# A change to a kernel

A Trainium2 kernel in Tile. Each change is traced through the code before it is run; then its result is given, and at the end why.

## The inputs

From the reference program:

~~~python
kernel_name = 'mk_conv_preact_d4_conv_nchw96_5e53a9'
~~~

The reference program's inputs, by name, type and shape:

~~~text
x: float32 [8, 96, 64, 64]
L0_conv_in_proj_w: float32 [384, 96]
L0_conv_conv_w: float32 [192, 1, 4]
L0_conv_conv_b: float32 [192]
L0_conv_x_proj_w: float32 [38, 192]
L0_conv_dt_proj_w: float32 [192, 6]
L0_conv_dt_proj_b: float32 [192]
L0_conv_A_log: float32 [192, 16]
L0_conv_D: float32 [192]
L0_conv_out_proj_w: float32 [96, 192]
L1_conv_w1: float32 [2, 4, 24, 24]
L1_conv_b1: float32 [2, 4, 24]
L1_conv_proj_w: float32 [96, 96]
L1_conv_proj_b: float32 [96]
L1_conv_bn_gamma: float32 [96]
L1_conv_bn_beta: float32 [96]
L2_conv_in_proj_w: float32 [384, 96]
L2_conv_off1_w: float32 [192, 192, 3, 3]
L2_conv_off1_b: float32 [192]
L2_conv_bn_gamma: float32 [192]
L2_conv_bn_beta: float32 [192]
L2_conv_bn_mean: float32 [192]
L2_conv_bn_var: float32 [192]
L2_conv_off2_w: float32 [2, 192, 1, 1]
L2_conv_x_proj_weight: float32 [4, 38, 192]
L2_conv_dt_projs_weight: float32 [4, 192, 6]
L2_conv_dt_projs_bias: float32 [4, 192]
L2_conv_A_logs: float32 [768, 16]
L2_conv_Ds: float32 [768]
L2_conv_ln_gamma: float32 [192]
L2_conv_ln_beta: float32 [192]
L2_conv_out_proj_w: float32 [96, 192]
L3_conv_weight: float32 [96, 96, 3, 3]
L3_conv_bias: float32 [96]
L3_conv_offset_w: float32 [18, 96, 3, 3]
L3_conv_offset_b: float32 [18]
L3_conv_mask_w: float32 [9, 96, 3, 3]
L3_conv_mask_b: float32 [9]
~~~

## The kernel

This version passes the check below. Parts that the changes do not touch are left out, as marked.

~~~python
import math
from contextlib import ExitStack
import numpy as np
import concourse.bass as bass
import concourse.tile as tile
from concourse import mybir
F32 = mybir.dt.float32
BF16 = mybir.dt.bfloat16
I32 = mybir.dt.int32
AF = mybir.ActivationFunctionType
ALU = mybir.AluOpType
PSUM = bass.MemoryType.PSUM
DRAM = bass.MemoryType.DRAM
NB = 8
CH = 96
IH = IW = 64
NP = IH * IW
NW = 512
NC = NP // NW
DI = 192
# ... lines 21 to 24 left out
GC2 = 32
HS2 = 4
# ... lines 27 to 34 left out
class Names:
    def __init__(self):
        self.n = 0
    def __call__(self, pool, shape, tag, dtype=F32, **kw):
        self.n += 1
        return pool.tile(list(shape), dtype, tag=tag, name=f"{tag}_{self.n}", **kw)
new = Names()
def shape_constants():
# ... lines 43 to 45 left out
    f["k_mean"] = np.full((HD, HD), 1.0 / DI)
# ... lines 47 to 51 left out
    f["k_rep"] = sel.reshape(LR, 2, 2, 128)
    f["k_one"] = (np.arange(LR) == RK)[:, None]
    red = np.zeros((128, 176))
    for d in range(GC):
        red[d * HS : (d + 1) * HS, 80 + d] = 1.0
# ... lines 57 to 63 stand in the diff
    f["k_fh"] = np.kron(np.eye(2), np.concatenate([c, -s], 1))
    f["k_fw"] = np.concatenate(
        [
            np.concatenate([c[:, :KF], -s[:, :KF]], 1),
            np.concatenate([s[:, :KF], c[:, :KF]], 1),
# ... lines 69 to 82 left out
    f["k_posy"] = (pix // IW)[:, :, None] - 1 + (tap // 3)[None, None, :]
    f["k_posx"] = (pix % IW)[:, :, None] - 1 + (tap % 3)[None, None, :]
# ... lines 85 to 87 left out
def lay_out(i):
# ... lines 89 to 101 left out
    for k in range(4):
        at = slice(24 * k, 24 * k + 24)
# ... lines 104 to 110 left out
    d["l2_wx"] = halves(i[p + "in_proj_w"][:DI])
    d["l2_off1"] = halves(i[p + "off1_w"].transpose(1, 2, 3, 0).reshape(DI, KT, DI))
# ... lines 113 to 121 left out
    d["l2_off2"] = halves(i[p + "off2_w"][:, :, 0, 0].T)
    d["l2_xp"] = halves(i[p + "x_proj_weight"].transpose(2, 0, 1))
    d["l2_dt"] = np.concatenate(
        [i[p + "dt_projs_weight"].transpose(2, 0, 1), i[p + "dt_projs_bias"][None]], 0
    )
# ... lines 127 to 133 stand in the diff
    d["l2_wout"] = halves(i[p + "out_proj_w"].T)
    p = "L3_conv_"
    om = np.concatenate([i[p + "offset_w"], i[p + "mask_w"]], 0)
    d["l3_om"] = om.transpose(1, 2, 3, 0).reshape(CH, KT, 3 * KT)
    d["l3_omb"] = np.concatenate([i[p + "offset_b"], i[p + "mask_b"]], 0)[:, None]
# ... lines 139 to 144 left out
class Shared:
    def __init__(self, ctx, tc, ins):
# ... lines 147 to 149 left out
        self.ident = self.load("k_ident")
# ... lines 151 to 162 left out
    def stats_tile(self, layer):
        return new(self.pool, [CH, NB, 2], f"stats{layer}")
    def rsqrt(self, out, var, pool, tag):
        n = var.shape[1]
        ve = new(pool, [CH, n], f"{tag}_ve")
        self.nc.vector.tensor_scalar(ve, var, EPS, None, ALU.add)
        self.nc.gpsimd.tensor_tensor(
            out, ve, self.mhalf[:CH, :].to_broadcast([CH, n]), ALU.pow
        )
    def group_stats(self, out, bns, pool, psum, tag):
        nc = self.nc
        mv = new(pool, [CH, 2], "gs_mv")
        nc.vector.bn_aggr(mv, bns)
# ... lines 176 to 179 left out
        nc.vector.tensor_tensor(d, mv[:, 0:1], out[:, 0:1], ALU.subtract)
        v = new(pool, [CH, 1], "gs_v")
        nc.vector.scalar_tensor_tensor(v, d, d, mv[:, 1:2], ALU.mult, ALU.add)
# ... lines 183 to 185 left out
    def image_stats(self, out, img, pool, psum, tag):
        bns = new(pool, [CH, NC, 6], "im_bns")
        for c in range(NC):
            self.nc.vector.bn_stats(bns[:, c, :], img[:, c * NW : (c + 1) * NW])
        self.group_stats(out, bns, pool, psum, tag)
    def normalise(self, out, img, st):
        self.nc.vector.tensor_scalar(
            out, img, st[:, 0:1], st[:, 1:2], ALU.subtract, ALU.mult
        )
LOG_EXP = "natural_log_exp_and_others"
EXP_TANH = "exp_and_others"
# ... lines 197 to 203 stand in the diff
    def __init__(self, S):
        self.S, self.plan = S, {}
    def at(self, t, what, run):
        self.plan.setdefault(t, {}).setdefault(what, []).append(run)
    def side(self, t, what):
        for run in self.plan.get(t, {}).get(what, ()):
            run()
    def run(self, order):
        with self.S.tc.manual_schedule():
            for t in range(min(self.plan), max(self.plan) + 1):
                for what in order:
                    self.side(t, what)
# ... lines 216 to 218 left out
class Slots(Plan):
    def __init__(self, S, consts, pool, psd, red, gc, ahead, spread):
        super().__init__(S)
        self.pool, self.psd, self.gc, self.ahead, self.spread = pool, psd, gc, ahead, spread
        self.red = S.load(red, consts)
        self.consts = consts
        self.minus = new(consts, [128, 1], "minus")
        S.nc.vector.memset(self.minus, -1.0)
# ... lines 227 to 229 left out
    def negative_exp(self, name):
        a = self.S.load(name, self.consts)
        flat = a.rearrange("p k g -> p (k g)") if len(a.shape) == 3 else a
        self.S.nc.scalar.activation(flat, flat, AF.Exp)
        self.S.nc.vector.tensor_scalar(flat, flat, -1.0, -1e-20, ALU.mult, ALU.min)
        return a
    def run(self):
        ts = list(self.plan) + [t + d for t in self.groups for d in (-self.ahead, 1)]
        with self.S.tc.manual_schedule():
            for t in range(min(ts), max(ts) + 1):
                self.slot(t)
    def slot(self, t):
        nc, G = self.S.nc, self.groups.get
        g = G(t + self.ahead)
        if g and g.part:
            g.dd = G(t + self.ahead - 1).dd
        elif g:
            g.dd = new(self.pool, [128, 2, NW], "dd", bufs=self.spread)
# ... lines 248 to 284 left out
        for engine in ("dve", "sp", "end"):
            self.side(t, engine)
    def total(self, g):
        y, first, last = g.y()
# ... lines 289 to 296 left out
    def steps(self, T, out, f, pre, u, reset):
        nc, S, st = self.S.nc, self.S, {}
        def first(h):
            def pe():
                st["p"] = pre(h)
            def act():
                if h == 0:
                    st["e"] = new(f, [HD, 2, NW], "sp_e")
                    st["m"] = new(f, [HD, 2, NW], "sp_m")
                nc.scalar.activation(st["e"][:, h, :], st["p"], AF.Abs)
                nc.scalar.activation(st["m"][:, h, :], st["p"], AF.Relu)
            self.at(T - 20 + h, "pe", pe)
            self.at(T - 19 + h, "first", act)
        first(0)
        first(1)
        def exp():
            nc.scalar.activation(st["e"], st["e"], AF.Exp, scale=-1.0)
# ... lines 314 to 319 left out
        def less():
            nc.scalar.activation(st["w"], st["w"], AF.Identity, bias=self.minus[:HD])
        for n, run in enumerate((exp, one, ln, less)):
            self.at(T - 18 + n, "act", run)
        def add():
            nc.gpsimd.tensor_tensor(st["m"], st["m"], st["s"], ALU.add)
        def lost():
            nc.gpsimd.tensor_tensor(st["w"], st["w"], st["e"], ALU.subtract)
        def delta():
            out["d"] = new(f, [HD, 2, 2, NW], "delta", bufs=2)
            nc.gpsimd.tensor_tensor(out["d"][:, :, 0, :], st["m"], st["w"], ALU.subtract)
        def delta_u():
            d = out["d"]
            for uv, dv, ov in u(d[:, :, 0, :], d[:, :, 1, :]):
                nc.gpsimd.tensor_tensor(ov, dv, uv, ALU.mult)
# ... lines 335 to 337 left out
        for n, run in enumerate((add, lost, delta, delta_u)):
            self.at(T - 15 + 2 * n, "pool", run)
class WideSlots(Slots):
    def run(self):
        ts = list(self.plan) + [t + d for t in self.groups for d in (-self.ahead, 4)]
        with self.S.tc.manual_schedule():
            for t in range(min(ts), max(ts) + 1):
                self.slot(t)
    def slot(self, t):
        nc, G = self.S.nc, self.groups.get
        g = G(t + self.ahead)
        if g and g.part:
# ... lines 350 to 376 stand in the diff
        self.side(t, "pe")
        g = G(t - 4)
        if g and g.late:
            self.total(g)
        self.side(t, "act")
# ... lines 382 to 391 stand in the diff
        if g and g.late:
            nc.gpsimd.tensor_tensor(g.dbu, g.h, g.c(), ALU.mult)
        g = G(t - 1)
        if g and not g.late:
            nc.vector.tensor_tensor(g.dbu, g.h, g.c(), ALU.mult)
        for engine in ("dve", "sp", "end"):
            self.side(t, engine)
class GroupStats:
    def __init__(self, S, slots, t, out, bns, pool, psum, tag, nm=None):
        nc, st = S.nc, {}
        def aggregate():
            st["mv"] = mv = new(pool, [CH, 2], "gs_mv")
            nc.vector.bn_aggr(mv, bns())
# ... lines 405 to 409 left out
        def spread():
            mv = st["mv"]
            nc.scalar.copy(out[:, 0:1], st["ps"][:CH, 0:1])
            st["d"] = d = new(pool, [CH, 1], "gs_d")
            nc.scalar.activation(d, mv[:, 0:1], AF.Square, bias=out[:, 0:1], scale=-1.0)
        def variance():
            st["ps"] = new(psum, [128, NW], tag)
            for n, v in enumerate((st["mv"][:, 1:2], st["d"])):
# ... lines 418 to 421 left out
        def root():
            nc.gpsimd.tensor_tensor(out[:, 1:2], st["ve"], S.mhalf[:CH], ALU.pow)
            if nm is not None:
                nc.gpsimd.tensor_tensor(nm, out[:, 0:1], out[:, 1:2], ALU.mult)
        def minus():
            nc.scalar.activation(nm, nm, AF.Copy, scale=-1.0)
        for n, engine, run in (
            (0, "dve", aggregate), (1, "pe", mean), (2, "first", spread), (2, "pe", variance),
            (3, "first", more), (3, "pool", root), (4, "act", minus),
        ):
            if run is not minus or nm is not None:
                slots.at(t + n, engine, run)
# ... lines 434 to 439 left out
def layer0(S, src, dst, st_in, st_out, images):
    tc, nc = S.tc, S.nc
    with ExitStack() as ctx:
        cp = ctx.enter_context(tc.tile_pool(name="l0c", bufs=1))
        fp = ctx.enter_context(tc.tile_pool(name="l0f", bufs=1))
# ... lines 445 to 448 left out
        psa = ctx.enter_context(tc.tile_pool(name="l0p", bufs=1, space=PSUM))
# ... lines 450 to 462 left out
        sl = Slots(S, cp, wp, psd, "k_red", GC, AHEAD, AHEAD + 1)
# ... lines 464 to 466 left out
        def image(b, B0):
# ... lines 468 to 477 left out
            def stats(c):
                def run():
                    nc.vector.bn_stats(
                        im["bns"][:, c, :], im["xn"][:, 3 + c * NW : 3 + (c + 1) * NW]
                    )
# ... lines 483 to 485 left out
                def run():
                    x = im["xn"][:, 3 + c * NW : 3 + (c + 1) * NW]
                    nc.scalar.activation(
                        x, x, AF.Identity, bias=im["nm"], scale=st_in[:, b, 1:2]
                    )
# ... lines 491 to 502 left out
        def chunk(im, b, c, T):
# ... lines 504 to 518 left out
                def run():
                    ch["ps"] = new(psa, [128, NW], "ps_a")
                    nc.tensor.matmul(
                        ch["ps"][:HD, :],
                        win[:, DI + h * HD : DI + (h + 1) * HD],
                        im["xn"][:, at + 3 : at + 3 + NW],
                        start=True,
                        stop=True,
                    )
                return run
            def raw(n):
                def run():
                    if n == 0:
                        ch["raw"] = new(fp, [HD, 4, NW], "raw")
                    nc.scalar.activation(
                        ch["raw"][:, n, :],
                        ch["ps"][:HD, :],
                        AF.Identity,
                        bias=convb[:, n : n + 1] if n < 2 else 0.0,
                    )
# ... lines 539 to 576 left out
                def pe():
                    ch["ps"] = ps = new(psa, [128, NW], "ps_a")
                    nc.tensor.matmul(ps, rep[:, what, s, :], ch["low"], start=True, stop=True)
                def act():
                    if s == 0:
                        ch[name] = new(fp, [128, 2, NW], f"{name}rep", bufs=2)
                    nc.scalar.copy(ch[name][:, s, :], ch["ps"])
# ... lines 584 to 589 left out
            def scan_of(n):
                def scan(i, out, da, dbu):
                    nc.vector.tensor_tensor_scan(
                        out, da, dbu, carry[:, n + i : n + i + 1] if c else 0.0, ALU.mult, ALU.add
                    )
                return scan
            def keep(t, n):
                def run():
                    for i, h in enumerate(sl.groups[t].h):
                        nc.scalar.copy(carry[:, n + i : n + i + 1], h[:, NW - 1 : NW])
                return run
            def y_of(h, g):
                def run():
                    if g == 0:
                        ch["y", h] = new(psy, [128, NW], "ps_y")
                    return ch["y", h][:HD, :], g == 0, g == NG - 1
                return run
            def skip(h):
                def run():
                    if h == 0:
                        ch["yg"] = new(fp, [HD, 2, NW], "yg", bufs=2)
                    nc.vector.scalar_tensor_tensor(
                        ch["yg"][:, h, :], ch["ug"][:, h, :], dcol[:, h : h + 1],
                        ch["y", h][:HD, :], ALU.mult, ALU.add,
                    )
# ... lines 615 to 634 left out
                def run():
                    if h == 0:
                        ch["po"] = new(psk, [128, NW], "ps_k")
                    nc.tensor.matmul(
                        ch["po"][:CH, :], wout[:, h, :], ch["yg"][:, h, :], start=h == 0, stop=h == 1
                    )
                return run
            def add():
                nc.vector.tensor_tensor(ch["xo"], ch["po"][:CH, :], ch["xo"], ALU.add)
                nc.vector.bn_stats(im["obns"][:, c, :], ch["xo"])
            def store():
# ... lines 646 to 661 left out
def layer1(S, src, mid, dst, st_in, st_out, images, finish, between):
    tc, nc = S.tc, S.nc
    with ExitStack() as ctx:
        cp = ctx.enter_context(tc.tile_pool(name="l1c", bufs=1))
# ... lines 666 to 677 left out
        bns = new(cp, [CH, len(images) * NC, 6], "bns")
        kept = {}
        with ctx1:
# ... lines 681 to 687 left out
            def down(im, q):
# ... lines 689 to 710 left out
            def along(im, k0):
# ... lines 712 to 720 left out
                nc.scalar.activation(
# ... lines 722 to 724 left out
                    scale=st_in[:, im["b"], 1:2],
# ... lines 726 to 798 left out
            def store(im):
# ... lines 800 to 805 left out
            def stats(im):
# ... lines 807 to 872 left out
class Finish:
# ... lines 874 to 882 left out
    def store(self, b, at, x):
        self.nc.sync.dma_start(self.dst[b][:, at], x)
ORDER = (0, 2, 1, 3)
PER = 12 * len(ORDER)
BLK = 2 * DI // 128
def weights2(S, cp):
    tc, nc = S.tc, S.nc
    with tc.tile_pool(name="l2s", bufs=4, space=PSUM) as psa:
# ... lines 891 to 920 left out
        with tc.tile_pool(name="l2t", bufs=1, side="right") as tp:
# ... lines 922 to 931 left out
            for n in range(4):
# ... lines 933 to 938 left out
                nc.scalar.copy(flat[:, at], ps[:CH, :432])
# ... lines 940 to 950 left out
            for k in range(4):
# ... lines 952 to 961 left out
                nc.tensor.matmul(ps[:CH, :DI], low, dtw[:RK, k, :], start=True, stop=True)
                nc.vector.tensor_copy(wd[:CH, m, :], ps[:CH, :DI])
# ... lines 964 to 968 left out
def layer2(S, src, dst, st_in, st_out, images, cp, W, ready, finish):
    tc, nc = S.tc, S.nc
    with ExitStack() as ctx:
        psd = ctx.enter_context(tc.tile_pool(name="l2q", bufs=3, space=PSUM))
        psy = ctx.enter_context(tc.tile_pool(name="l2y", bufs=1, space=PSUM))
        psa = ctx.enter_context(tc.tile_pool(name="l2p", bufs=1, space=PSUM))
# ... lines 975 to 979 left out
        )
        fp = ctx.enter_context(tc.tile_pool(name="l2f", bufs=1, reuse_waits="tile"))
        wp = ctx.enter_context(tc.tile_pool(name="l2w", bufs=1, reuse_waits="tile"))
        dp = ctx.enter_context(tc.tile_pool(name="l2d", bufs=2, space=DRAM))
# ... lines 984 to 989 stand in the diff
        def shift(b):
            nc.vector.scalar_tensor_tensor(
                nm[b], st_in[:, b, 0:1], -1.0, st_in[:, b, 1:2], ALU.mult, ALU.mult
            )
# ... lines 994 to 996 left out
        for k in range(3):
            t = new(cp, [CH, 10, IW + 2], f"pad{k}")
            nc.gpsimd.memset(t, 0.0)
            pads.append(t)
        for k in range(2):
            t = new(cp, [CH + 1, NW], f"xs{k}")
            nc.gpsimd.memset(t[CH : CH + 1], 1.0)
            samples.append(t)
        def patches(v, k):
            return v[:, 4 * k : 4 * k + 4, :].rearrange("p h (n w) -> p n h w", w=4)
        def turned(v):
            return v.rearrange("p (n h w) -> p n w h", h=4, w=4)
        def front(ch, b, pad, xs, c, B):
            lo, hi = int(c == 0), 10 - int(c == NC - 1)
            def load():
                ch["x"] = new(fp, [128, 10 * IW], "xl")[:CH]
                r = 8 * c - 1
                nc.sync.dma_start(
                    ch["x"][:, : (hi - lo) * IW], src[b][:, (r + lo) * IW : (r + hi) * IW]
                )
            def normal():
                nc.scalar.activation(
                    pad[:, lo:hi, 1 : IW + 1],
                    ch["x"][:, : (hi - lo) * IW].rearrange("p (h w) -> p h w", w=IW),
                    AF.Identity,
                    bias=nm[b],
                    scale=st_in[:, b, 1:2],
                )
            def border():
                r = 0 if c == 0 else 9
                nc.gpsimd.memset(pad[:, r, :], 0.0)
            sl.at(B - 100, "sp", load)
            sl.at(B - 89, "act", normal)
            if c in (0, NC - 1):
                sl.at(B - 89, "pool", border)
# ... lines 1032 to 1046 left out
                def run():
                    if m == 0:
                        ch["t"] = new(fp, [HD, 2, NW], "off")
                    nc.scalar.activation(
                        ch["t"][:, m, :], ch["pk"][:HD, :], AF.Identity,
                        bias=sh[:, m : m + 1], scale=sc[:, m : m + 1],
                    )
# ... lines 1054 to 1057 left out
            ):
                k = 0
                for t, taps in slots:
                    sl.at(B + t, "pe", conv(m, k, k + taps))
                    k += taps
                sl.at(B + last, "first", conv_out(m))
# ... lines 1064 to 1066 left out
            sl.at(B - 58, "act", gelu)
            def offset(a):
                def pe():
                    ch["pa"] = new(psa, [128, NW], "ps_a")
                    for h in range(2):
                        nc.tensor.matmul(
                            ch["pa"][:CH, :],
                            off2[:, h, a : a + 1].to_broadcast([HD, CH]),
                            ch["t"][:, h, :],
                            start=h == 0,
                            stop=h == 1,
                        )
                def act():
                    if a == 0:
                        ch["f"] = new(fp, [CH, 2, NW], "fr")
                    nc.scalar.copy(ch["f"][:, a, :], ch["pa"][:CH, :])
                sl.at(B - 56 + a, "pe", pe)
                sl.at(B - 55 + a, "first", act)
# ... lines 1085 to 1088 left out
            def place():
                f = ch["f"]
                nc.scalar.activation(f, f, AF.Identity, bias=sl.half[:CH], scale=0.5)
                nc.scalar.preload_act_table_set(LOG_EXP)
            sl.at(B - 54, "act", tanh)
            sl.at(B - 53, "act", place)
            v = pad[:, 1:10, :]
            fx = lambda: ch["f"][:, 1].rearrange("p (h w) -> p h w", h=8)
            fy = lambda: ch["f"][:, 0].rearrange("p (h w) -> p h w", h=8)
            def lines():
                ch["dx"] = new(fp, [CH, 9, IW], "bl_d")
                nc.gpsimd.tensor_tensor(
                    ch["dx"], v[:, :, 2 : IW + 2], v[:, :, 1 : IW + 1], ALU.subtract
                )
            def part(name, r):
                def run():
# ... lines 1105 to 1132 stand in the diff
                    nc.tensor.matmul(
                        ch["pa"],
                        wuu.rearrange("c m o -> c (m o)")[:, j * 128 : (j + 1) * 128],
                        xs[:CH],
                        start=True,
                        stop=True,
                    )
                def act():
                    if j == 0:
                        ch["u"] = new(fp, [128, BLK, NW], "u")
                    nc.scalar.copy(ch["u"][:, j, :], ch["pa"])
                sl.at(B - 32 + j, "pe", pe)
                sl.at(B - 31 + j, "first", act)
            for j in range(BLK):
                inner(j)
            def both():
                ch["pa"] = new(psa, [128, NW], "ps_a")
                for o in range(2):
                    nc.tensor.matmul(
                        ch["pa"], bc_w[:, o].rearrange("c m s -> c (m s)"),
                        turned(xs[:CH]) if o else xs[:CH], start=o == 0, stop=o == 1,
                    )
            def both_out():
                ch["bc"] = new(fp, [128, 10 * IW], "xl")[:, :NW]
                nc.scalar.copy(ch["bc"], ch["pa"])
# ... lines 1158 to 1181 stand in the diff
                def pe():
                    ch["pa"] = new(psa, [128, NW], "ps_a")
                    for k in range(2):
                        nc.tensor.matmul(
                            ch["pa"][:HD, k * 256 : (k + 1) * 256],
                            win[:, DI + m * HD : DI + (m + 1) * HD],
                            patches(x, k),
                            start=True,
                            stop=True,
                        )
                def act():
                    if m == 0:
                        ch["z"] = new(fp, [HD, 2, NW], "z")
                    nc.scalar.copy(ch["z"][:, m, :], ch["pa"][:HD, :])
                sl.at(T + 3 * m, "pe", pe)
                sl.at(T + 1 + 3 * m, "first", act)
# ... lines 1198 to 1203 left out
        def pair(ch, xs, n, T):
            st, pr = {}, {}
            def first(j):
                def pe():
                    st["p"] = new(psa, [128, NW], "ps_a")
                    at = n * 2 * DI + j * 128
                    nc.tensor.matmul(
                        st["p"],
                        wd.rearrange("c m o -> c (m o)")[:, at : at + 128],
                        turned(xs) if n else xs,
# ... lines 1214 to 1216 left out
                def act():
                    if j == 0:
                        st["e"] = new(fp, [128, BLK, NW], "sp_e")
                        pr["d"] = new(fp, [128, BLK, 2, NW], "delta", bufs=2)
                    nc.scalar.activation(st["e"][:, j, :], st["p"], AF.Abs)
                    nc.scalar.activation(pr["d"][:, j, 0, :], st["p"], AF.Relu)
                sl.at(T - 29 + j, "pe", pe)
                sl.at(T - 28 + j, "first", act)
            def exp():
                nc.scalar.activation(st["e"], st["e"], AF.Exp, scale=-1.0)
            def one():
                st["w"] = new(fp, [128, BLK, NW], "sp_w")
                nc.scalar.activation(st["w"], st["e"], AF.Identity, bias=S.one)
            def ln():
                st["s"] = new(fp, [128, BLK, NW], "sp_s")
                nc.scalar.activation(st["s"], st["w"], AF.Ln)
            def less():
                nc.scalar.activation(st["w"], st["w"], AF.Identity, bias=sl.minus)
            for m, run in enumerate((exp, one, ln, less)):
                sl.at(T - 25 + m, "act", run)
            def block(j):
                e, w, s = (lambda k=k: st[k][:, j, :] for k in "ews")
                d = lambda: pr["d"][:, j, 0, :]
                def add():
                    nc.gpsimd.tensor_tensor(d(), d(), s(), ALU.add)
                def lost():
                    nc.gpsimd.tensor_tensor(w(), w(), e(), ALU.subtract)
                def delta():
                    nc.gpsimd.tensor_tensor(d(), d(), w(), ALU.subtract)
                def delta_u():
                    d, du, u = pr["d"][:, j, 0, :], pr["d"][:, j, 1, :], ch["u"][:, j, :]
                    split = lambda v: v.rearrange("p (n w h) -> p n w h", h=4, w=4)
                    if n:
                        nc.gpsimd.tensor_tensor(split(du), split(d), turned(u), ALU.mult)
                    else:
                        nc.gpsimd.tensor_tensor(du, d, u, ALU.mult)
                def edges():
                    v = pr["d"][:, j, 0, :].rearrange("p (n l) -> p n l", l=16)
                    edge = min(max(DI - j * 128, 0), 128)
                    for lo, hi, at in ((0, edge, 0), (edge, 128, 15)):
                        if lo < hi:
# ... lines 1258 to 1309 stand in the diff
            def spread(name, what, t):
                def run():
                    dr[name] = new(fp, [128, 4, NW], f"{name}rep{(n // 2 + n) % 2}")
                    at = n * 2 * NS + what * NS
                    nc.sync.dma_start(
# ... lines 1315 to 1322 stand in the diff
            spread("c", 1, T + (1 if n % 2 else -5))
            def scan(out, da, dbu):
                way = slice(None, None, -1 if k // 2 else 1)
                nc.vector.tensor_tensor_scan(
                    out[:, way], da[:, way], dbu[:, way], 0.0, ALU.mult, ALU.add
                )
            def y_of(h, e):
                def run():
                    if e == 0:
                        ch["y", h] = new(psy, [128, NW], "ps_y")
                        if n < 2:
                            nc.tensor.matmul(
                                ch["y", h][:HD, :], wds[:, h * HD : (h + 1) * HD], xs[:CH],
                                start=True, stop=False,
                            )
                    return ch["y", h][:HD, :], n >= 2 and e == 0, n < 2 and e == 11
                return run
            def steps_of(h, g):
# ... lines 1341 to 1355 stand in the diff
                    at = 4 * (3 * h + g) + 2 * part
                    sl.groups[T + 12 * h + e] = Group(
                        n=g, a=acol[:, k, at : at + 2], steps=steps_of(h, g), part=part,
# ... lines 1359 to 1365 stand in the diff
                def run():
                    if h == 0:
                        ch["yy"] = new(fp, [HD, 2, NW], "yy")
                    nc.scalar.copy(ch["yy"][:, h, :], turned(ch["y", h][:HD, :]))
                return run
            def columns(h):
                def pe():
                    nc.tensor.matmul(
                        ch["y", h][:HD, :], S.ident[:HD, :HD], ch["yy"][:, h, :],
                        start=False, stop=True,
                    )
                def act():
                    nc.scalar.copy(
                        ch["yy"][:, h, :].rearrange("p (n h w) -> p n h w", h=4, w=4),
                        ch["y", h][:HD, :].rearrange("p (n w h) -> p n h w", w=4, h=4),
                    )
                sl.at(B + 37 + 12 * h, "pe", pe)
                sl.at(B + 37 + 12 * h, "act", act)
            def centred(m):
                def pe():
                    ch["pk"] = new(psa, [128, NW], "ps_a")
                    for h in range(2):
                        nc.tensor.matmul(
                            ch["pk"][:HD, :], centre[:, int(h != m), :], ch["yy"][:, h, :],
                            start=h == 0, stop=h == 1,
                        )
                def act():
                    if m == 0:
                        ch["yc"] = new(fp, [HD, 2, NW], "yc")
                        ch["sq"] = new(fp, [HD, 2, NW], "off")
                    nc.scalar.copy(ch["yc"][:, m, :], ch["pk"][:HD, :])
                    nc.scalar.activation(ch["sq"][:, m, :], ch["pk"][:HD, :], AF.Square)
                sl.at(B + 51 + m, "pe", pe)
                sl.at(B + 52 + m, "first", act)
            def variance():
                ch["pk"] = new(psa, [128, NW], "ps_a")
# ... lines 1402 to 1405 left out
            def root():
                p = ch["pk"][:HD, :]
                nc.scalar.activation(p, p, AF.Ln, bias=S.eps[:HD])
                nc.scalar.activation(p, p, AF.Exp, scale=-0.5)
            def scaled():
                m = ch["pk"][:HD, :].unsqueeze(1).to_broadcast([HD, 2, NW])
                nc.vector.tensor_tensor(ch["yc"], ch["yc"], m, ALU.mult)
            def gated(h):
                y = ch["yc"][:, h, :]
                nc.gpsimd.tensor_tensor(y, y, ch["z"][:, h, :], ALU.mult)
            def residual():
                xo = new(fp, [128, 10 * IW], "xl")[:CH, :NW]
                ch["xo"] = xo.rearrange("c (h w) -> c h w", w=IW)
# ... lines 1419 to 1421 left out
            def out(n):
                if n == 0:
                    ch["pk"] = new(psa, [128, NW], "ps_a")
# ... lines 1425 to 1429 left out
            def plus():
                for k in range(2):
                    nc.tensor.matmul(
                        ch["pk"][:CH, k * 256 : (k + 1) * 256], S.ident[:CH, :CH],
                        patches(ch["xo"], k), start=False, stop=k == 1,
                    )
            def sum_out():
                for k in range(2):
                    nc.scalar.copy(
                        patches(ch["xo"], k),
# ... lines 1440 to 1443 left out
            def stats():
                nc.vector.bn_stats(im["bns"][:, c, :], ch["xo"].rearrange("c h w -> c (h w)"))
            def store():
# ... lines 1447 to 1449 left out
            sl.at(B + 13, "act", rows(0))
            sl.at(B + 25, "act", rows(1))
            for h in range(2):
                columns(h)
                centred(h)
                sl.at(B + 62 + h, "pool", lambda h=h: gated(h))
                sl.at(B + 77 + h, "pe", lambda h=h: out(h))
# ... lines 1457 to 1463 stand in the diff
                GroupStats(S, sl, B + 93, st_out[:, b, :], lambda: im["bns"], fp, psa, "ps_a")
        rest = [(n, b, q) for n, b in enumerate(images[ready:]) for q in range(4)]
        late_bns = [new(fp, [CH, NC, 6], f"lbns{n}") for n in range(len(images) - ready)]
        def piece(n, b, q, m, T0, T):
            p, at = {}, slice(q * 1024, q * 1024 + 1024)
            def load():
                p["y"] = new(wp, [128, 1024], "dbu", bufs=8)
                if m < SPREAD2:
                    p["x"] = new(wp, [128, 1024], "dd", bufs=SPREAD2)
# ... lines 1473 to 1478 left out
            def add():
                y, x = p["y"][:CH], p["x"][:CH]
                nc.vector.tensor_tensor(x, x, y, ALU.add)
                for k in range(2):
                    nc.vector.bn_stats(late_bns[n][:, 2 * q + k, :], x[:, k * NW : (k + 1) * NW])
            sl.at(T0, "sp", load)
            sl.at(T, "act", gelu)
            sl.at(T, "dve", add)
            sl.at(T + 1, "sp", lambda: finish.store(b, at, p["x"][:CH]))
        def tables():
            nc.scalar.preload_act_table_set(LOG_EXP)
        for k, (T0, T) in enumerate(((-92, -62), (-60, -48), (-46, -13))):
            for m, r in enumerate(rest[5 * k : 5 * k + 5 + (k == 2)]):
                piece(*r, m, T0, T)
            if rest:
                sl.at(T, "act", tables)
        for n, b in enumerate(images[ready:]):
            GroupStats(
                S, sl, 48 * n - 3, st_in[:, b, :], lambda n=n: late_bns[n], fp, psa, "ps_a", nm[b]
            )
        for n, b in enumerate(images):
            im = {"bns": new(fp, [CH, NC, 6], f"bns{n % 2}")}
            for c in range(NC):
                i, ch = NC * n + c, {}
                B, pad, xs = PER * i, pads[i % 3], samples[i % 2]
                front(ch, b, pad, xs, c, B)
                for m, k in enumerate(ORDER):
                    T = B + 24 * (m // 2)
                    if m % 2 == 0:
                        pr = pair(ch, xs, m // 2, T)
                    direction(ch, pr, xs, k, m, T)
                gates(ch, pad, B + 50)
                end(ch, im, b, c, B)
        sl.run()
def layer3(S, src, table, dst, st_in, images):
    tc, nc = S.tc, S.nc
    NT = NP // 128
    with ExitStack() as ctx:
        cp = ctx.enter_context(tc.tile_pool(name="l3c", bufs=1))
# ... lines 1518 to 1521 left out
        psa = ctx.enter_context(tc.tile_pool(name="l3p", bufs=1, space=PSUM))
# ... lines 1523 to 1533 left out
        nm = {b: new(cp, [CH, 1], f"nm3_{b}") for b in images}
        for b in images:
            nc.vector.scalar_tensor_tensor(
                nm[b], st_in[:, b, 0:1], -1.0, st_in[:, b, 1:2], ALU.mult, ALU.mult
            )
        xpad = new(cp, [CH, IH + 2, IW + 2], "xpad")
# ... lines 1540 to 1542 left out
        nc.gpsimd.memset(xpad[:, 1 : IH + 1, IW + 1 : IW + 2], 0.0)
        plan = Plan(S)
        def image(b, P, n):
            im = {}
            start = P - (60, 27, 42, 46, 50)[min(n, 4)]
            def load(c):
                def sp():
                    im["x", c] = x = new(wp, [CH, NW], "xl3", bufs=6)
                    nc.sync.dma_start(x, src[b][:, c * NW : (c + 1) * NW])
                def act():
                    x = im["x", c]
                    nc.scalar.activation(
                        x, x, AF.Identity, bias=nm[b], scale=st_in[:, b, 1:2]
                    )
                    nc.scalar.copy(
                        xpad[:, 1 + 8 * c : 9 + 8 * c, 1 : IW + 1],
                        x.rearrange("p (h w) -> p h w", h=8),
                    )
                plan.at(start + (c if n != 1 else 0), "sp", sp)
                plan.at(start + (4 + c if n != 1 else 1 + c), "act", act)
            def turn(c):
                def pe():
                    im["ps"] = ps = new(psu, [128, NW], "ps_u")
                    for j in range(4):
                        nc.tensor.transpose(
                            ps[:, j * CH : (j + 1) * CH],
                            im["x", c][:, j * 128 : (j + 1) * 128],
                            S.ident[:CH, :CH],
                        )
                def act():
                    if c == 0:
                        im["xt"] = new(mp, [128, NT, CH], "xt")
                    nc.scalar.copy(
                        im["xt"][:, 4 * c : 4 * c + 4, :].rearrange("p t c -> p (t c)"),
                        im["ps"][:, : 4 * CH],
                    )
                plan.at(start + (6 + c if n != 1 else 2 + c), "pe", pe)
                plan.at(start + (7 + c if n != 1 else 3 + c), "first", act)
# ... lines 1581 to 1640 left out
            def part(i0, i1):
# ... lines 1642 to 1645 left out
                def axis(a):
# ... lines 1647 to 1649 left out
                        vec.tensor_tensor(p(), at(im["of"])[:, :, a:18:2], at(pos[a]), ALU.add)
                    def clamp():
                        vec.tensor_scalar(cl(), p(), 0.0, IH - 1.5, ALU.max, ALU.min)
                    def whole():
                        vec.tensor_copy(ii(), cl())
# ... lines 1655 to 1660 left out
                    def rest():
# ... lines 1662 to 1666 left out
                    def run():
                        q = s_(f"w{a}{k}")
                        nc.scalar.activation(q, q if k else s_("p"), AF.Abs)
                        nc.scalar.activation(q, q, AF.Relu, bias=S.one, scale=-1.0)
# ... lines 1671 to 1682 left out
                    def run():
                        if "wt" not in im:
                            im["wt"] = new(ip, [128, NT, KT, 4], "wt")
                        vec.tensor_tensor(
                            at(im["wt"])[:, :, :, q], s_(f"w1{q // 2}"), s_(f"w0{q % 2}"), ALU.mult
                        )
# ... lines 1689 to 1713 left out
        def tiles(im, b, P, n):
            flat = table[b].rearrange("n q c -> n (q c)")
            def tile(i):
# ... lines 1717 to 1750 left out
                def turn():
                    st["ps"] = ps = new(pst, [128, 2 * NW], "ps_t")
                    sums = st["s"].rearrange("p k c -> p (k c)")
                    for m, (at, n) in reversed(list(enumerate(blocks))):
                        nc.tensor.transpose(
                            ps[:n, m * 128 : (m + 1) * 128], sums[:, at : at + n], S.ident
                        )
# ... lines 1758 to 1772 left out
            def group(g):
# ... lines 1774 to 1787 left out
                def add():
                    nc.scalar.activation(st["x"], st["po"][:CH, :], AF.Identity, bias=bias)
                def store():
# ... lines 1791 to 1803 left out
def program(tc, ins, out, images=range(NB), layers=(0, 1, 2, 3)):
    images = list(images)
    with ExitStack() as ctx:
        S = Shared(ctx, tc, ins)
# ... lines 1808 to 1813 left out
        held, ready, finish = [], 0, None
        def weights():
            cp = ctx2.enter_context(tc.tile_pool(name="l2c", bufs=1, side="right"))
# ... lines 1817 to 1839 left out
def first_stats(S, src, st, images):
    with S.tc.tile_pool(name="fs", bufs=2) as p, S.tc.tile_pool(name="fp", bufs=2, space=PSUM) as q:
# ... lines 1842 to 1850 left out
    new.n = 0
# ... lines 1852 to 1860 left out
~~~

## The check

Each version is built for the chip and then run in the instruction-level simulator with its race detector on. The run must end, and the outputs must be finite and agree with the reference within bounds. A version can fail by a data race, a semaphore race, a deadlock, NaN or inf, wrong values, a read of memory that it has not written, or a refusal by the build. The simulator fills memory that was never written with NaN and refuses most reads of bytes that still belong to an earlier tile. Tile gives a tile its slot at its first write; tiles of one tag take their slots in the order in which the code first writes them, while other ready work may be reordered; a deadlock over slots is found when the kernel is built. The race detector takes semaphore waits and drains, with what follows from them, as order. Queue order serves between TensorE's matmuls and transposes, except in the row-tile case below; on another engine it does not order a compute instruction's write after an earlier compute instruction's read, whatever the distance. It also counts as data races, when nothing orders them, two engines on one PSUM bank and 32-partition quadrant, reads included; two matmuls from different row tiles of one tiling mode into one bank and quadrant; and two Pool instructions in which different Q7 cores both read or both write the same 16 partitions, the cores being counted from each operand's start partition. A wait on an engine's compute instruction covers its earlier compute instructions. Most reads of SBUF or PSUM bytes last written under another tensor's name are refused, padding included.

## Change 1, to the kernel above

~~~diff
--- before.py
+++ after.py
@@ -57,7 +57,7 @@
     f["k_red"] = red
     red = np.zeros((128, 160))
     for d in range(GC2):
-        red[d::GC2, 64 + d] = 1.0
+        red[d * HS2 : (d + 1) * HS2, 64 + d] = 1.0
     f["k_red2"] = red
     a = 2.0 * np.pi * np.outer(np.arange(64), np.arange(64)) / 64.0
     c, s = np.cos(a) / 8.0, np.sin(a) / 8.0
@@ -127,7 +127,7 @@
     d["l2_alog"] = (
         i[p + "A_logs"]
         .reshape(4, DI // GC2, GC2, HS2, 4)
-        .transpose(3, 2, 0, 1, 4)
+        .transpose(2, 3, 0, 1, 4)
         .reshape(128, 4, 4 * DI // GC2)
     )
     d["l2_d"] = i[p + "Ds"].reshape(4, DI)
@@ -197,7 +197,7 @@
 FAR = 1e25
 AHEAD = 4
 AHEAD2, SPREAD2 = 6, 4
-LATE2 = (15, 18, 20, 38, 40)
+LATE2 = (17, 20, 38)
 def log_exp_tables(S):
     S.tc.keep_in_program_order(S.nc.scalar.preload_act_table_set(LOG_EXP))
 class Plan:
@@ -350,27 +350,22 @@
             g.dd = G(t + self.ahead - 1).dd
         elif g:
             g.dd = new(self.pool, [128, 2, NW], "dd", bufs=self.spread)
-            for p in range(0, 128, self.gc):
-                nc.sync.dma_start(
-                    g.dd[p : p + self.gc].rearrange("p x l -> p (x l)"), g.steps()
-                )
+            nc.sync.dma_start(
+                g.dd.rearrange("p x l -> p (x l)"),
+                g.steps().unsqueeze(1).to_broadcast([self.gc, 128 // self.gc, 2 * NW]),
+            )
         g = G(t + 1)
         if g:
             g.da = new(self.psd, [128, 2, NW], "ps_d")
             for i in range(2):
-                da = g.dbu if g.turn and i else g.da
-                nc.scalar.activation(da[:, i, :], g.dd[:, 0, :], AF.Exp, scale=g.a[:, i : i + 1])
-            if g.turn:
-                g.turn(g.da[:, 1, :])
+                nc.scalar.activation(
+                    g.da[:, i, :], g.dd[:, 0, :], AF.Exp, scale=g.a[:, i : i + 1]
+                )
         self.side(t, "first")
         g = G(t)
         if g:
             g.h = g.dbu if g.late else g.da
-            if g.turn:
-                g.scan(g.h[:, 0, :], g.da[:, 0, :], g.dbu[:, 0, :])
-                g.scan(g.h[:, 1, :], g.dbu[:, 1, :], g.da[:, 1, :])
-            else:
-                g.scan(*(v.rearrange("p i l -> p (i l)") for v in (g.h, g.da, g.dbu)))
+            g.scan(*(v.rearrange("p i l -> p (i l)") for v in (g.h, g.da, g.dbu)))
         g = G(t - 2)
         if g and not g.late:
             self.total(g)
@@ -382,10 +377,8 @@
         g = G(t + 2)
         if g:
             g.dbu = new(self.pool, [128, 2, NW], "dbu", bufs=8)
-            n = 1 if g.turn else 2
             nc.gpsimd.tensor_tensor(
-                g.dbu[:, :n, :], g.dd[:, 1:2, :].to_broadcast([128, n, NW]), g.b()[:, :n, :],
-                ALU.mult,
+                g.dbu, g.dd[:, 1:2, :].to_broadcast([128, 2, NW]), g.b(), ALU.mult
             )
         self.side(t, "pool")
         g = G(t - 2)
@@ -984,6 +977,8 @@
         sl = WideSlots(S, cp, wp, psd, "k_red2", GC2, AHEAD2, SPREAD2)
         log_exp_tables(S)
         acol = sl.negative_exp("l2_alog")
+        minus = new(cp, [CH, CH], "minus_i")
+        nc.vector.tensor_scalar(minus, S.ident[:CH, :CH], -1.0, None, ALU.mult)
         far = new(cp, [128, NW // 16], "far")
         nc.vector.memset(far, FAR)
         nm = {b: new(cp, [CH, 1], f"nm{b}") for b in images}
@@ -1105,28 +1100,47 @@
                     ch[name] = new(fp, [CH, 8, IW], f"bl_{name}")
                     nc.gpsimd.tensor_tensor(ch[name], ch["dx"][:, r : r + 8, :], fx(), ALU.mult)
                 return run
-            def whole(name, r):
-                return lambda: nc.gpsimd.tensor_tensor(
-                    ch[name], ch[name], v[:, r : r + 8, 1 : IW + 1], ALU.add
-                )
-            def between():
-                nc.gpsimd.tensor_tensor(ch["bot"], ch["bot"], ch["top"], ALU.subtract)
+            def between(n):
+                def run():
+                    if n == 0:
+                        ch["pa"] = new(psa, [128, NW], "ps_a")
+                    for sign, corner, rest in ((S.ident, 2, "bot"), (minus, 1, "top")):
+                        nc.tensor.matmul(
+                            ch["pa"][:CH, :],
+                            sign[:CH, :CH],
+                            pad[:, corner : corner + 8, 1 : IW + 1] if n == 0 else ch[rest],
+                            start=n == 0 and corner == 2,
+                            stop=n == 1 and corner == 1,
+                        )
+                return run
+            def between_out():
+                nc.scalar.copy(ch["bot"].rearrange("p h w -> p (h w)"), ch["pa"][:CH, :])
             def down():
                 nc.gpsimd.tensor_tensor(ch["bot"], ch["bot"], fy(), ALU.mult)
-            def sampled():
-                for k in range(2):
-                    nc.gpsimd.tensor_tensor(
-                        xs[:CH, k * 256 : (k + 1) * 256].rearrange("p (n h w) -> p n h w", h=4, w=4),
-                        patches(ch["top"], k),
-                        patches(ch["bot"], k),
-                        ALU.add,
-                    )
-            for t, run in (
-                (-53, lines), (-52, part("top", 0)), (-51, part("bot", 1)),
-                (-50, whole("top", 0)), (-49, whole("bot", 1)), (-48, between),
-                (-47, down), (-46, sampled),
+            def sampled(n):
+                def run():
+                    if n == 0:
+                        ch["pa"] = new(psa, [128, NW], "ps_a")
+                    parts = (pad[:, 1:9, 1 : IW + 1], ch["top"]) if n == 0 else (ch["bot"],)
+                    for k in range(2):
+                        for i, v in enumerate(parts):
+                            nc.tensor.matmul(
+                                ch["pa"][:CH, k * 256 : (k + 1) * 256],
+                                S.ident[:CH, :CH],
+                                patches(v, k),
+                                start=n == 0 and k == 0 and i == 0,
+                                stop=n == 1 and k == 1,
+                            )
+                return run
+            def sampled_out():
+                nc.scalar.copy(xs[:CH], ch["pa"][:CH, :])
+            for t, engine, run in (
+                (-54, "pool", lines), (-52, "pool", part("top", 0)), (-51, "pool", part("bot", 1)),
+                (-50, "pe", between(0)), (-49, "pe", between(1)), (-48, "first", between_out),
+                (-47, "pool", down), (-39, "pe", sampled(0)), (-38, "pe", sampled(1)),
+                (-37, "first", sampled_out),
             ):
-                sl.at(B + t, "pool", run)
+                sl.at(B + t, engine, run)
             def inner(j):
                 def pe():
                     ch["pa"] = new(psa, [128, NW], "ps_a")
@@ -1158,24 +1172,9 @@
             def both_store():
                 ch["rows"] = new(dp, [128, NW], "bcd")
                 nc.sync.dma_start(ch["rows"], ch["bc"])
-            def over():
-                ch["pa"] = new(psa, [128, NW], "ps_a")
-                for k in range(4):
-                    at = slice(k * 128, (k + 1) * 128)
-                    nc.tensor.transpose(ch["pa"][:, at], ch["bc"][:, at], S.ident)
-            def over_out():
-                ch["bt"] = new(fp, [128, 4, 2, HS2], "bt", bufs=2)
-                nc.scalar.copy(
-                    ch["bt"],
-                    ch["pa"].rearrange(
-                        "p (k n o w s q) -> p k n o w s q", k=4, n=2, o=2, w=2, s=HS2
-                    )[:, :, :, 1, 0, :, 3],
-                )
-            sl.at(B - 37, "pe", both)
-            sl.at(B - 36, "first", both_out)
-            sl.at(B - 36, "sp", both_store)
-            sl.at(B - 35, "pe", over)
-            sl.at(B - 34, "first", over_out)
+            sl.at(B - 36, "pe", both)
+            sl.at(B - 35, "first", both_out)
+            sl.at(B - 35, "sp", both_store)
         def gates(ch, pad, T):
             x = pad[:, 1:9, 1 : IW + 1]
             def gate(m):
@@ -1258,52 +1257,10 @@
                             nc.scalar.copy(v[lo:hi, :, at], far[lo:hi])
                 for i, run in enumerate((add, lost, delta, delta_u)):
                     sl.at(T - 22 + BLK * i + j, "pool", run)
-                sl.at(T - (12, 11, 8)[j], "act", edges)
+                sl.at(T - 12 + j, "act", edges)
             for j in range(BLK):
                 first(j)
                 block(j)
-            def rows(q):
-                def pe():
-                    pr["pa"] = new(psa, [128, NW], "ps_a")
-                    for k in range(2):
-                        at = slice((2 * q + k) * 128, (2 * q + k + 1) * 128)
-                        for j in range(1, BLK):
-                            c = k * 256 + (j - 1) * 128
-                            nc.tensor.transpose(
-                                pr["pa"][:, c : c + 128], pr["d"][:, j, 1, at], S.ident
-                            )
-                def act():
-                    if q == 0:
-                        pr["du"] = new(fp, [128, 4, DI], "turned")
-                    v = pr["pa"].rearrange("p (k c) -> p k c", k=2)
-                    nc.scalar.copy(pr["du"][:, 2 * q : 2 * q + 2, :], v[:, :, 64:])
-                sl.at(T - 10 + q, "pe", pe)
-                sl.at(T - 9 + q, "first", act)
-            rows(0)
-            rows(1)
-            def scaled(m):
-                def run():
-                    if m == 0:
-                        pr["prod"] = new(fp, [128, 4, 6, HS2, GC2], "prod")
-                    k, q = m // HS2, m % HS2
-                    nc.scalar.activation(
-                        pr["prod"][:, k, :, q, :],
-                        pr["du"][:, k, :].rearrange("p (g c) -> p g c", c=GC2),
-                        AF.Copy,
-                        scale=ch["bt"][:, k, n, q : q + 1],
-                    )
-                return run
-            m = 0
-            for t, count in (
-                (
-                    (-7, 2), (-4, 2), (-3, 2), (-2, 1), (-1, 1), (0, 1), (2, 1), (3, 3), (4, 1),
-                    (5, 2),
-                ),
-                ((-7, 3), (-6, 3), (-5, 3), (-4, 1), (-3, 1), (-2, 1), (3, 2), (4, 2)),
-            )[n]:
-                for _ in range(count):
-                    sl.at(T + t, "act", scaled(m))
-                    m += 1
             return pr
         def direction(ch, pr, xs, k, n, T):
             dr = {}
@@ -1315,8 +1272,8 @@
                         dr[name].rearrange("p q l -> p (q l)"),
                         ch["rows"][at : at + NS]
                         .rearrange("(s q) l -> s (q l)", q=4)
-                        .unsqueeze(1)
-                        .to_broadcast([HS2, GC2, 4 * NW]),
+                        .unsqueeze(0)
+                        .to_broadcast([GC2, HS2, 4 * NW]),
                     )
                 sl.at(t, "sp", run)
             spread("b", 0, T - (2 if n % 2 else 8))
@@ -1341,15 +1298,6 @@
                 row = (n % 2) * DI + h * HD + g * GC2
                 j, r = row // 128, row % 128
                 return lambda: pr["d"][r : r + GC2, j].rearrange("p x l -> p (x l)")
-            def turn_of(h, g):
-                def run(out):
-                    for k in range(4):
-                        nc.tensor.transpose(
-                            out[:, k * 128 : (k + 1) * 128],
-                            pr["prod"][:, k, 3 * h + g].rearrange("p s c -> p (s c)"),
-                            S.ident,
-                        )
-                return run
             for h in range(2):
                 for i in range(6):
                     part, g, e = i % 2, i // 2, i + 6 * int(h != n % 2)
@@ -1359,7 +1307,6 @@
                         b=lambda p=part: dr["b"][:, 2 * p : 2 * p + 2, :],
                         c=lambda p=part: dr["c"][:, 2 * p : 2 * p + 2, :],
                         y=y_of(h, e), scan=scan, late=24 * (n // 2) + 12 * h + e in LATE2,
-                        turn=turn_of(h, g) if n % 2 and part else None,
                     )
         def end(ch, im, b, c, B):
             def rows(h):
@@ -1457,7 +1404,7 @@
             for t, engine, run in (
                 (54, "pe", variance), (55, "first", root), (56, "dve", scaled),
                 (74, "sp", residual), (78, "pe", plus), (79, "first", sum_out),
-                (79, "dve", stats), (80, "sp", store),
+                (80, "dve", stats), (80, "sp", store),
             ):
                 sl.at(B + t, engine, run)
             if c == NC - 1:
~~~

### Trace

1. The hunks, in order.
 - `k_red2` and `l2_alog`: partition order goes from p = s*32+c to p = c*4+s.
 - `LATE2`: five entries become (17, 20, 38).
 - `slot`: one broadcast DMA fills `dd`; the `turn` branches go, and `dbu` is written in full by Pool.
 - `layer2`: a new `minus_i` tile [96,96].
 - Bilinear steps: four Pool steps become `between` and `sampled` matmuls into `ps_a`, with copies at "first".
 - `both` moves from B-37 to B-36; `over` and `bt` go.
 - `pair`: `rows`, `scaled`, `turned` and `prod` go, and `edges` moves to T-12+j.
 - `spread` broadcasts with the axes swapped; `turn_of` goes; `stats` moves from 79 to 80.

2. Does every user of the partition order change together? `red[d * HS2 : (d + 1) * HS2, 64 + d]` sums p = 4d..4d+3. `.transpose(2, 3, 0, 1, 4)` makes the leading axes (32, 4), so p = 4c+s. The `dd` source is [32, 4, 1024], so row c serves p = 4c..4c+3. `.unsqueeze(0).to_broadcast([GC2, HS2, 4 * NW])` gives p = 4c+s the values of states 4s to 4s+3. All four agree.

3. Is the `dd` DMA legal? The source is an SBUF slice whose dim 0 is 32 partitions; the added dim has step 0 and the last runs 1024 elements. The Trainium skill says that SBUF DMA patterns take partitions from dim 0 alone and that a source may repeat. The destination has 128 partitions outermost. Legal.

4. Does anything still read what was removed? `turn`, `prod`, `bt` and `turned` have no printed reader left. `g.dbu` is now written over both halves before `g.scan` reads it, so the half that ACT once wrote into `dbu` has a new writer. Space shrinks apart from 384 bytes per partition for `minus_i`.

5. Do `edges` still follow the products? `delta_u` for j runs on Pool at T-22+9+j = T-13+j, and `edges` at T-12+j. The first `dd` load is at T-6. The three edges at T-12, T-11 and T-10 precede it.

6. Does `LATE2` break the accumulation ends? A late group totals at t+4, the others at t+2. Entry 20 totals at 24 and entry 23, which carries stop, at 25. Entry 17 totals at 21, entry 38 at 42. The starts are at e = 0, and none of these entries has e = 0. The ends hold.

7. Arithmetic of `between`: trip n=0 adds pad rows 2..9 and subtracts rows 1..8; n=1 adds `bot` and subtracts `top`. Start is set only for n=0 with corner 2, stop only on the last matmul. `part` fills top and bot at -52 and -51, before trip 1 at -49. The sum equals the old `bot - top`.

8. Arithmetic of `sampled`: start is set only on k=0, i=0 of trip 0. That clears the bits of the bank, so the first k=1 matmul overwrites and later ones add. The sum is pad + top + bot in patch order, the old layout of `xs`. `xs` is complete at "first" of -37; `both` reads it at -36 and `inner` from -32. The ones row 96 is untouched. Values close.

9. `ps_a` has one slot: `l2p` has bufs=1, `l2q` takes 3 x 2 banks, `l2y` one and `l2p` one, which is all 8. Within a slot time "first" comes before "pe", so a tile written at t and read at "first" of t+1 holds time t. Modulo PER = 48, the printed users are: gates 2 and 5; centred 3 and 4; variance through `scaled` 6 to 8; sampled 9 and 10; both 12; inner 16 to 18; pair 19 to 21 and 43 to 45; out and plus 29 and 30; offset 40 and 41; between -50 and -49, which is 46 and 47. The conv times are left out.

10. Do `sampled` and `both` fit? `scaled` reads its tile on "dve" at time 8, and `sampled(0)` opens at time 9. `sampled_out` is at "first" of 11 and `both` opens at 12. These fit the printed users.

11. Is 46 and 47 free? `GroupStats(S, sl, B + 93, ..., psa, "ps_a")` puts `mean` on "pe" at B+94 and `variance` at B+95, which are 46 and 47. `spread` reads at "first" of B+95 and `more` at "first" of B+96. Chunk 7 ends image 0 with B = 336, so mean is at 430 and variance at 431. Chunk 10 has B = 480, so `between(0)` is at 430 and `between(1)` at 431. With the default eight images chunk 10 exists. The late calls at `48 * n - 3` land on the same residues.

12. The order inside each list is the order of `at` calls. `end` of chunk 7 is called before `front` of chunk 10. PE at 430: mean opens tile X1, then `between(0)` opens X2, which must wait until `spread` has read X1. `spread` is on ACT and needs only mean, so this pair resolves.

13. PE at 431: `variance` comes first and executes `st["ps"] = new(psum, [128, NW], tag)`, tile X3. Its first write needs the slot of X2. X2 is freed only after `between(1)` has written it and `between_out` has read it. `between(1)` stands behind `variance` in the same PE list, and `between_out` stands behind `more`, which reads X3, in the ACT list at 432. In the order written, variance waits for X2's release, that release waits for `between(1)`, and `between(1)` waits behind variance.

14. Could reordering break the cycle? `between(1)` is not a first write, so a scheduler free to hoist ready work could put it ahead of variance and `between_out` ahead of `more`. These instructions are issued under `S.tc.manual_schedule()`, whose name and use point to an order kept as written. Its code is not printed, so this remains the uncertainty. In the version before, both bilinear sums were on Pool, and no printed `ps_a` tile crossed times 46 and 47 of the group statistics.

15. Remaining places. `pad` is rewritten for chunk i+3 at B+55, after gates at B+53. `xs` for chunk i+2 is written at B+59, past its readers near B+12. `stats` at 80 follows `sum_out` at 79. None adds a fault.

16. Weighing: layout, arithmetic and operands hold. The one fault is the single `ps_a` slot, claimed by `between` across the two times in which the group statistics open and reopen it. With the written order kept, the cycle at 431 is certain and should be found at build. The forecast is a deadlock, with a pass possible if the scheduler hoists `between(1)`.

Verdict before the run: it deadlocks (chance of passing: 36 in 100).

### Result

The version deadlocked.

~~~text
DeadlockException: Deadlock detected!
Tile ps_a_5833_21936 (needed by I-21937, InstMatmult from kernel.py::411) is waiting for a slot of tag 'ps_a' of pool 'l2p' (bufs=1); all of that tag's slots are held by ps_a_5828_21923.
Tile dd_5850_21997 (needed by I-21998, InstDMACopy from kernel.py::353) is waiting for a slot of tag 'dd' of pool 'l2w' (bufs=4); all of that tag's slots are held by dd_5817_21897, dd_5826_21917, dd_5835_21944, dd_5844_21972.
If the tiles on a line above must be live at the same time, raise bufs= for their tag or give some of them another tag.
  line 1804, in kernel: with tile.TileContext(nc) as tc:
~~~

## Trying a fix

Step 13 found this fault. `ps_a_5833`, wanted by the matmul at line 411, is the tile of `variance`; `ps_a_5828`, the holder, is that of `between(0)`. The late calls in step 11 likely meet it first, at -2 and -1. The `dd_5850` line follows from the stall.

~~~diff
--- before.py
+++ after.py
@@ -1137,6 +1137,6 @@
             for t, engine, run in (
                 (-54, "pool", lines), (-52, "pool", part("top", 0)), (-51, "pool", part("bot", 1)),
-                (-50, "pe", between(0)), (-49, "pe", between(1)), (-48, "first", between_out),
-                (-47, "pool", down), (-39, "pe", sampled(0)), (-38, "pe", sampled(1)),
+                (-48, "pe", between(0)), (-47, "pe", between(1)), (-46, "first", between_out),
+                (-45, "pool", down), (-39, "pe", sampled(0)), (-38, "pe", sampled(1)),
                 (-37, "first", sampled_out),
             ):
~~~

The sum now holds `ps_a` over residues 0 and 1. `more` reads at "first" of 0, before it opens; `between_out` reads at "first" of 2, before the gate opens on "pe". `down` at -45 still precedes `sampled(1)` at -38. The left-out conv times should end before -58, so they stay clear. Values do not change. A fault in the broadcasts or a race, hidden by the build's stop, is the remaining risk; a pass is likely. Chance of passing: 83 in 100.

The patched version passed the check.

The pass confirms that moving `between` to residues 0 and 1 removes the slot cycle; the patched version was not run on a chip. The patch cures the fault, keeps both matmul sums, and gives up two slot times of slack before `sampled(1)`. One move clears both the late and the in-loop statistics, and neither was tested alone. That the convolution times stay clear was a guess at left-out lines, which the pass bears out for slots.

## Why change 1 failed

The rule comes from the message and the check's text: with one slot in a tag, a tile's first write waits until the previous tile is released, so, where `manual_schedule` keeps the written order, nothing that this release needs may stand behind that write on its engine, or behind anything on another engine that waits for that write. Before the change the bilinear sums ran on Pool and took no `ps_a` tile, so among the printed users the statistics had residues 46 and 47 to themselves. With `between` at B-48 and B-47, the last read of the variance tile comes first, and each tile is read out before the next opens.

On a chip. The build stops while the instructions are being ordered, so no program exists and nothing reaches a chip.

The trace in hindsight. The forecast was right. Steps 11 to 13 decided it, and they hold. The example followed, chunk 7 against chunk 10 at 430 and 431, recounts correctly but is likely not the one met first: the late call with n=0 would meet chunk 1 at -2 and -1, if `ready`, set in left-out lines, leaves an image to it. Step 11 mentions that call as landing "on the same residues" without following it.

Step 14 rested on the unseen `manual_schedule`; the result settles that no reordering rescued `between(1)`. Step 9 left the convolution times open, and the passing run of the patched version shows no slot deadlock from them.

To carry over. When a sum moves into a single-slot PSUM tag and keeps its tile open over several slot times, list every user of that tag by time modulo the period, once-per-image users included, and look at each one that opens a tile before the last access to the open one. Under `manual_schedule`, such an order is safe when every remaining access to the open tile can finish without the new tile's first write, as `spread` can in step 12; it deadlocks when one of them stands behind that write, on the same engine or through another.
